# A change to a kernel

A Trainium2 kernel in Tile for eight cores. Each change is traced through the code before it is run; then its result is given, and at the end why.

## The inputs

From the reference program:

~~~python
kernel_name = 'mk_seq_postln_d1_jaxref_r8_4fed11'
~~~

The reference program's inputs, by name, type and shape, before any split over the cores:

~~~text
L0_attn_x: bfloat16 [4, 512, 256]
L0_attn_W_in: bfloat16 [256, 512]
L0_attn_conv_w: bfloat16 [256, 256, 4]
L0_attn_conv_b: bfloat16 [256]
L0_attn_W_x: bfloat16 [256, 160]
L0_attn_W_dt: bfloat16 [128, 256]
L0_attn_b_dt: bfloat16 [256]
L0_attn_A_log: bfloat16 [256, 16]
L0_attn_D: bfloat16 [256]
L0_attn_W_out: bfloat16 [256, 256]
L0_ffn_w_router: bfloat16 [256]
L0_ffn_wq: bfloat16 [256, 2048]
L0_ffn_bq: bfloat16 [2048]
L0_ffn_wk: bfloat16 [256, 1024]
L0_ffn_bk: bfloat16 [1024]
L0_ffn_wv: bfloat16 [256, 1024]
L0_ffn_bv: bfloat16 [1024]
L0_ffn_wo: bfloat16 [2048, 256]
L0_ffn_w_gate: bfloat16 [256, 1024]
L0_ffn_w_up: bfloat16 [256, 1024]
L0_ffn_w_down: bfloat16 [1024, 256]
L0_ffn_ln1_w: bfloat16 [256]
L0_ffn_ln2_w: bfloat16 [256]
~~~

## The kernel

This version passes the check below.

~~~python
import math
import numpy as np
import concourse.bass as bass
from concourse import mybir
from concourse.libnrt import PhysicalAddress, get_dma_mask_from_physical, logical_to_physical_core_id
F32, F16, BF, U32 = mybir.dt.float32, mybir.dt.float16, mybir.dt.bfloat16, mybir.dt.uint32
A = mybir.AluOpType
AF = mybir.ActivationFunctionType
X = mybir.AxisListType.X
EIGHT = ("core_a", "core_b", "hbm")
def input_shard_spec():
    return {
        "L0_attn_x": (("core_a", "core_b"), None, None),
        "L0_attn_W_dt": (None, "hbm"),
        "L0_attn_b_dt": ("hbm",),
        "L0_attn_A_log": ("hbm", None),
        "L0_attn_D": ("hbm",),
        "L0_ffn_wq": (None, EIGHT),
        "L0_ffn_bq": (EIGHT,),
        "L0_ffn_wk": (None, EIGHT),
        "L0_ffn_bk": (EIGHT,),
        "L0_ffn_wv": (None, EIGHT),
        "L0_ffn_bv": (EIGHT,),
    }
C_I, C_Z, C_IOTA, C_IOTB, C_TCOL, C_BAT, C_I2 = 0, 128, 376, 440, 504, 508, 516
C_END = 580
CH = [(0, 128), (128, 256), (384, 128)]
def _const16():
    p = np.arange(128)
    c = np.zeros((128, C_END), np.float32)
    c[:, C_I:C_I + 128] = np.eye(128)
    c[p, C_Z + 120 + p // 16] = 1.0
    c[:, C_IOTA:C_IOTA + 64] = np.arange(64)[None, :]
    c[:, C_IOTB:C_IOTB + 64] = 511 - 2 * np.arange(64)[None, :]
    c[:, C_TCOL:C_TCOL + 4] = p[:, None] + 128 * np.arange(4)[None, :]
    c[:, C_I2:C_I2 + 64] = (p[:, None] % 64 == np.arange(64)[None, :])
    c[:, C_BAT:C_BAT + 8] = 512 * (np.arange(8) // 2)[None, :]
    return c.astype(np.float16)
def _trig():
    inv = 1.0 / 10000.0 ** (np.arange(0, 128, 2, dtype=np.float32) / np.float32(128))
    ang = np.arange(512, dtype=np.float32)[:, None] * inv.astype(np.float32)
    return np.concatenate([np.cos(ang), np.cos(ang), np.sin(ang), np.sin(ang)], -1).astype(np.float16)
def kernel(tc, ins, outs):
    nc = tc.nc
    ve, sc, pe, gp, sp = nc.vector, nc.scalar, nc.tensor, nc.gpsimd, nc.sync
    out = outs[0][:, :, :].flatten_outer_dims()
    W = {k: ins[k][tuple(slice(None) for _ in ins[k].shape)] for k in ins}
    cst_d = nc.inline_tensor(_const16(), name="cst16")
    eye_d = nc.inline_tensor(np.eye(128, dtype=np.float32), name="eye32")
    trig_d = nc.inline_tensor(_trig(), name="trig16")
    ENG = mybir.EngineType
    with (
        tc.sbuf_pool(name="w", bufs=1) as wp,
        tc.sbuf_pool(name="t", bufs=2) as tp,
        tc.psum_pool(name="ps", bufs=1) as pp,
    ):
        def psum(tag, bufs):
            return pp.tile([128, 512], F32, tag=tag, bufs=bufs, name=f"ps_{tag}")
        def psA():
            return psum("A", 2)
        def psB():
            return psum("B", 4)
        def psO():
            return psum("O", 1)
        def T(shape, dt, name):
            return wp.tile(list(shape), dt, name=name)
        yall0 = T([128, 8, CH[0][1]], F16, "yall0")
        yp = {c: T([128, CH[c][1]], F16, f"yp{c}") for c in (1, 2)}
        ball = [T([128, 8, 128 if n_ == 128 else 256], BF, f"ball{c}") for c, (_, n_) in enumerate(CH)]
        xg = T([128, 8, 130], F16, "xg")
        aall = T([128, 8, 64], BF, "aall")
        fall = T([128, 2, 256], BF, "fall")
        xn = T([128, 4, 256], BF, "xn")
        cw = T([128, 2, 1024], BF, "cw")
        cst = T([128, C_END], F16, "cst")
        win = T([128, 2, 512], BF, "win")
        wx = T([128, 2, 160], BF, "wx")
        wdt = T([128, 128], BF, "wdt")
        wout = T([128, 2, 256], BF, "wout")
        rowsL = T([32, 128], BF, "rowsL")
        alog = T([128, 2, 16], BF, "alog")
        cbr = T([128, 256], BF, "cbr")
        bvr = T([128, 128], BF, "bvr")
        dbc = T([128, 128], BF, "dbc")
        I32 = T([128, 128], F32, "I32")
        wrb = T([128, 256], BF, "wrb")
        zz = T([128, 256], F16, "zz")
        ve.memset(zz[:], 0.0)
        bdr2 = T([128, 2, 2, 64], BF, "bdr2")
        ve.memset(cbr[:], 0.0)
        ve.memset(bdr2[:], 0.0)
        ve.memset(bvr[:], 0.0)
        onesr = T([128, 256], F16, "onesr")
        ve.memset(onesr[:], 1.0)
        ve.memset(rowsL[:], 0.0)
        cwv = W["L0_attn_conv_w"].rearrange("(h o) i k -> h o (i k)", h=2)
        xv = W["L0_attn_x"][0].rearrange("(i p) c -> p i c", p=128)
        winv = W["L0_attn_W_in"].rearrange("(h p) c -> p h c", p=128)
        sp.dma_start(out=cst[:, 0:C_I + 128], in_=cst_d[:, 0:C_I + 128])
        sc.dma_start(out=xn[:, 0, :], in_=xv[:, 0, :])
        sc.dma_start(out=cw[:, 0, :], in_=cwv[0])
        sp.dma_start(out=win[:, :, 0:256], in_=winv[:, :, 0:256])
        sp.dma_start(out=cw[:, 1, :], in_=cwv[1])
        sc.preload_act_table_set("natural_log_exp_and_others")
        for j in range(2):
            gp.dma_start(out=alog[64 * j:64 * j + 64], in_=W["L0_attn_A_log"].rearrange("(s p) n -> p s n", p=64))
        gp.dma_start(out=cbr[0:1, :], in_=W["L0_attn_conv_b"][None, :])
        gp.dma_start(out=bdr2[0:1], in_=W["L0_attn_b_dt"].rearrange("(z c) -> z c", z=2)[None, :, None, :].to_broadcast([1, 2, 2, 64]))
        sp.dma_start(out=xn[:, 1:3, :], in_=xv[:, 1:3, :])
        sp.dma_start(out=cst[:, C_I + 128:], in_=cst_d[:, C_I + 128:])
        sp.dma_start(out=wx[:], in_=W["L0_attn_W_x"].rearrange("(h p) c -> p h c", p=128))
        sp.dma_start(out=wdt[:], in_=W["L0_attn_W_dt"][:, :])
        sp.dma_start(out=dbc[:], in_=W["L0_attn_D"][None, :].to_broadcast([128, 128]))
        sp.dma_start(out=xn[:, 3, :], in_=xv[:, 3, :])
        sp.dma_start(out=win[:, :, 256:512], in_=winv[:, :, 256:512])
        sp.dma_start(out=wout[:], in_=W["L0_attn_W_out"].rearrange("(h p) c -> p h c", p=128))
        sp.dma_start(out=I32[:], in_=eye_d[:])
        sp.dma_start(out=wrb[:], in_=W["L0_ffn_w_router"][None, :].to_broadcast([128, 256]))
        row_src = [("L0_ffn_bq", 2), ("L0_ffn_bk", 1), ("L0_ffn_ln1_w", 2), ("L0_ffn_ln2_w", 2), ("L0_ffn_w_router", 2)]
        r0 = {}
        n = 0
        for name, k in row_src:
            r0[name] = n
            sp.dma_start(out=rowsL[n:n + k, :], in_=W[name].rearrange("(k c) -> k c", c=128))
            n += k
        sp.dma_start(out=bvr[0:1, :], in_=W["L0_ffn_bv"][None, :])
        G = T([128, 4, 512], F16, "G")
        sp.dma_start(out=G[:, :, 256:512], in_=trig_d.rearrange("(i p) c -> p i c", p=128))
        wqk = T([128, 2, 3, 128], BF, "wqk")
        wv_ = T([128, 2, 128], BF, "wv_")
        wo = T([128, 16, 256], BF, "wo")
        wg = T([128, 2, 1024], BF, "wg")
        wu = T([128, 2, 1024], BF, "wu")
        wd = T([128, 8, 256], BF, "wd")
        sp.dma_start(out=wqk[:, :, 0:2, :], in_=W["L0_ffn_wq"].rearrange("(h p) (a c) -> p h a c", p=128, a=2))
        sp.dma_start(out=wqk[:, :, 2, :], in_=W["L0_ffn_wk"].rearrange("(h p) c -> p h c", p=128))
        sp.dma_start(out=wv_[:], in_=W["L0_ffn_wv"].rearrange("(h p) c -> p h c", p=128))
        sp.dma_start(out=wo[:], in_=W["L0_ffn_wo"].rearrange("(j p) c -> p j c", p=128))
        sp.dma_start(out=wg[:], in_=W["L0_ffn_w_gate"].rearrange("(h p) c -> p h c", p=128))
        sp.dma_start(out=wu[:], in_=W["L0_ffn_w_up"].rearrange("(h p) c -> p h c", p=128))
        sp.dma_start(out=wd[:], in_=W["L0_ffn_w_down"].rearrange("(j p) c -> p j c", p=128))
        I16 = cst[:, C_I:C_I + 128]
        pid_v = ve.partition_id()
        half_v = ve.snap(pid_v % 2)
        pid_p = pe.partition_id()
        half_p = pe.snap(pid_p % 2)
        oth_p = pe.snap(1 - pid_p % 2)
        bat_p = pe.snap((pid_p // 2) * 2)
        pid_g = gp.partition_id()
        half_g = gp.snap(pid_g % 2)
        def const(v, name):
            t = T([128, 1], F32, name)
            gp.memset(t[:], v)
            return t
        eps5 = const(1e-5, "eps5")
        eps6 = const(1e-6, "eps6")
        epsr = const(1e-11, "epsr")
        epsb = const(2.5e-11, "epsb")
        ones16 = T([128, 128], F16, "ones16")
        gp.memset(ones16[:], 1.0)
        for c in (1, 2):
            gp.memset(yp[c][:], 0.0)
        gp.memset(fall[:], 0.0)
        cT = T([128, 2, 4, 256], F16, "cT")
        cwr = cw[:].rearrange("p h (i k) -> p h i k", k=4)
        E16 = T([128, 2048], F16, "E16")
        EA = T([128, 2048], BF, "EA")
        a32 = T([128, 2, 16], F32, "a32")
        ah = T([128, 2, 16], BF, "ah")
        D2 = T([128, 2, 512], F16, "D2")
        wdt2 = T([128, 2, 2, 64], BF, "wdt2")
        xs = T([128, 2, 512], F16, "xs")
        wxB = T([128, 2, 2, 128], F16, "wxB")
        diagD = T([128, 128], F16, "diagD")
        xT = T([128, 2, 512], BF, "xT")
        xcp = T([128, 2, 516], F16, "xcp")
        gp.memset(xcp[:, :, 0:3], 0.0)
        u = T([128, 2, 512], F16, "u")
        BC = T([128, 2, 512], F16, "BC")
        du = T([128, 512], F16, "du")
        sr = T([128, 512], F16, "sr")
        dAr = {k: [T([128, k, 512 // k + 2], F32, f"dA{k}_{j}") for j in range(4)] for k in (2, 4)}
        bur = {k: [T([128, k, 512 // k + 2], F16, f"bu{k}_{j}") for j in range(4)] for k in (2, 4)}
        HH = [T([128, 16, n_ + 2], F16, f"HH{c}") for c, (_, n_) in enumerate(CH)]
        st = T([128, 4, 6], F32, "st")
        mv = T([128, 4, 2], F32, "mv")
        ow = T([128, 4], F32, "ow")
        lv = T([128, 3, 4], F32, "lv")
        dl = T([128, 2, 4], F32, "dl")
        sg = T([128, 4], F32, "sg")
        nbg = T([128, 4], F32, "nbg")
        rstd = T([128, 4], F32, "rstd")
        rc = T([128, 2, 4], F32, "rc")
        junk = T([128, 4, 256], F32, "junk")
        score = T([128, 4], F32, "score")
        wrf = T([128, 256], F32, "wrf")
        sw = T([128, 1], F32, "sw")
        PX = T([128, 4, 32], F16, "PX")
        vecs = T([128, 32], F32, "vecs")
        vrot = T([128, 32], F32, "vrot")
        wrot = T([128, 2, 3, 128], BF, "wrot")
        rrot = T([32, 128], BF, "rrot")
        wrc = T([128, 2], F16, "wrc")
        iot = T([128, 2, 32], F16, "iot")
        iot4 = T([128, 4, 32], F16, "iot4")
        cnt = T([128, 4, 2], F32, "cnt")
        scale = 1.0 / math.sqrt(128.0)
        scr = T([128, 4], F16, "scr")
        tcol = T([128, 4], F16, "tcol")
        def vec(name, k=0):
            j = r0[name] + k
            return vecs[:, j:j + 1]
        def v2(ap, n):
            return ap[:, 0:2 * n].rearrange("p (h t) -> p h t", h=2)
        def evict(eng, dst, src):
            if eng is sc:
                sc.activation(dst, src, AF.Copy)
            else:
                ve.tensor_copy(dst, src)
        def warm(k, n):
            ps = psB()
            for _ in range(k):
                pe.matmul(ps[:, 0:n], zz[:, 0:128], zz[:, 0:n], start=True, stop=True)
        def conv_weights(oh):
            for ih in range(2):
                ps = psB()
                for k in range(4):
                    pe.matmul(ps[:, k * 128:(k + 1) * 128], cwr[:, oh, ih * 128:(ih + 1) * 128, k], I16, start=True, stop=True)
                evict(sc if ih == 0 else ve, cT[:, ih, :, oh * 128:(oh + 1) * 128], ps[:].rearrange("p (k o) -> p k o", k=4))
        def f1(c, eng, bank=psA):
            t0, n = CH[c]
            ps = bank()
            for h in range(2):
                for i in range(n // 128):
                    pe.matmul(ps[:, h * n + i * 128:h * n + (i + 1) * 128], xn[:, t0 // 128 + i, h * 128:(h + 1) * 128], I16, start=True, stop=True)
            evict(eng, xT[:, :, t0:t0 + n], v2(ps, n))
        def f2(c, bank=psA):
            t0, n = CH[c]
            ps = bank()
            for o in range(2):
                for h in range(2):
                    pe.matmul(ps[:, o * n:(o + 1) * n], win[:, h, o * 128:(o + 1) * 128], xT[:, h, t0:t0 + n], start=(h == 0), stop=(h == 1))
            return lambda eng: evict(eng, xcp[:, :, 3 + t0:3 + t0 + n], v2(ps, n))
        def conv_mms(c, ps):
            t0, n = CH[c]
            for o in range(2):
                first = True
                for h in range(2):
                    for k in range(4):
                        pe.matmul(ps[:, o * n:(o + 1) * n], cT[:, h, k, o * 128:(o + 1) * 128], xcp[:, h, t0 + k:t0 + k + n], start=first, stop=False)
                        first = False
                        yield
                pe.matmul(ps[:, o * n:(o + 1) * n], cbr[:, o * 128:(o + 1) * 128], onesr[:, 0:n], start=False, stop=True)
                yield
        def run(gen, k=99):
            for _ in range(k):
                if next(gen, 1):
                    return
        def silu_a(ps, w, tag):
            e = tp.tile([128, w], F32, tag=tag, name=tag)
            sc.activation(e[:], ps[:, 0:w], AF.Exp, scale=-1.0)
            sc.activation(e[:], e[:], AF.Ln, bias=1.0)
            sc.activation(e[:], e[:], AF.Exp, scale=-1.0)
            return e
        def f3u(c, ps, e):
            t0, n = CH[c]
            ve.tensor_tensor(u[:, :, t0:t0 + n], v2(ps, n), v2(e, n), A.mult)
            return lambda: sc.activation(xs[:, :, t0:t0 + n], v2(ps, n), AF.Copy)
        def f4(c, eng):
            t0, n = CH[c]
            sl = slice(t0, t0 + n)
            ps = psA()
            pb = (psB if c == 0 else psA)()[:, 0:2 * n]
            for h in range(2):
                pe.matmul(ps[:, 0:n], wx[:, h, 0:128], u[:, h, sl], start=(h == 0), stop=(h == 1))
            dt = tp.tile([128, 256], F16, tag="dt", name="dt")
            evict(eng, dt[:, 0:n], ps[:, 0:n])
            def bc_mm():
                for z in range(2):
                    for h in range(2):
                        pe.matmul(pb[:, z * n:(z + 1) * n], wxB[:, h, z, :], u[:, h, sl], start=(h == 0), stop=(h == 1))
            def wdt_mm():
                for z in range(2):
                    o = ps[:, z * n:(z + 1) * n]
                    pe.matmul(o, wdt2[:, z].rearrange("p j c -> p (j c)"), dt[:, 0:n], start=True, stop=False)
                    pe.matmul(o, bdr2[:, z].rearrange("p j c -> p (j c)"), onesr[:, 0:n], start=False, stop=True)
            p = tp.tile([128, 512], F32, tag="p", name="p")
            def softplus():
                sp_exp()
                sp_ln()
            def sp_exp():
                sc.activation(p[:, 0:2 * n], ps[:, 0:2 * n], AF.Exp)
            def sp_ln():
                sc.activation(p[:, 0:2 * n], p[:, 0:2 * n], AF.Ln, bias=1.0)
            def bc():
                sc.activation(BC[:, :, sl], pb.rearrange("p (h t) -> p h t", h=2), AF.Copy)
            def fin():
                ve.scalar_tensor_tensor(D2[:, :, sl], v2(p, n), 20.0, v2(ps, n), A.min, A.max)
                for z in range(2):
                    q = slice(64 * z, 64 * z + 64)
                    ve.tensor_tensor(du[q, sl], D2[q, z, sl], u[q, bass.ds(half_v, 1), sl].rearrange("p a t -> p (a t)"), A.mult)
            return bc_mm, wdt_mm, (sp_exp, sp_ln) if c == 1 else softplus, bc, fin
        def gate(t0, n):
            sl = slice(t0, t0 + n)
            ps = psA()
            for h in range(2):
                pe.matmul(ps[:, 0:n], win[:, h, bass.ds(half_p * 128 + 256, 128)], xT[:, h, sl], start=(h == 0), stop=(h == 1))
            e = silu_a(ps, n, f"eg{n}")
            return lambda: ve.tensor_tensor(sr[:, sl], ps[:, 0:n], e[:], A.mult)
        ybank = psum("Y", 1)
        units = []
        for c, (_, n_) in enumerate(CH):
            units += [(c, g, 512 // n_) for g in range(0, 16, 512 // n_)]
        first = {c: min(i for i, w in enumerate(units) if w[0] == c) for c in range(3)}
        pdu = {}
        dub_ = {}
        hcs = {}
        def ring(i):
            c, g0, k = units[i]
            return dAr[k][i % 4], bur[k][i % 4]
        def bcast(i):
            c, g0, k = units[i]
            t0, n = CH[c]
            sl = slice(t0, t0 + n)
            pd, pu = psB(), psB()
            pdu[i] = (pd, pu)
            for j in range(k):
                g = g0 + j
                pe.matmul(pd[:, j * n:(j + 1) * n], EA[:, g * 128:(g + 1) * 128], D2[:, g // 8, sl], start=True, stop=True)
            for j in range(k):
                g = g0 + j
                pe.matmul(pu[:, j * n:(j + 1) * n], E16[:, g * 128:(g + 1) * 128], du[:, sl], start=True, stop=True)
        on_pool = (3, 11)
        direct = (0, 1)
        def dub_act(i):
            pd, pu = pdu[i]
            if i in direct:
                dub_[i] = pu
            else:
                dub = tp.tile([128, 512], F16, tag="dub", bufs=4, name="dub")
                dub_[i] = dub
                sc.activation(dub[:], pu[:], AF.Copy)
        def da_act(i):
            c, g0, k = units[i]
            sc.activation(ring(i)[0][:, :, 2:], pdu[i][0][:].rearrange("p (j t) -> p j t", j=k), AF.Exp)
        def act(i):
            dub_act(i)
            da_act(i)
        def bu(i):
            c, g0, k = units[i]
            t0, n = CH[c]
            (gp if i in on_pool else ve).tensor_tensor(ring(i)[1][:, :, 2:], dub_[i][:].rearrange("p (j t) -> p j t", j=k),
                             BC[:, 0:1, t0:t0 + n].to_broadcast([128, k, n]), A.mult)
        def carry(i):
            c, g0, k = units[i]
            if c:
                gp.tensor_copy(ring(i)[1][:, :, 1], HH[c - 1][:, g0:g0 + k, CH[c - 1][1] + 1])
        def scan(i):
            c, g0, k = units[i]
            f = lambda ap: ap.rearrange("p j t -> p (j t)")
            dA, bu_ = ring(i)
            ve.tensor_tensor_scan(f(HH[c][:, g0:g0 + k, :]), f(dA[:]), f(bu_[:]), 0.0, A.mult, A.add)
        def hc(i, eng=None):
            c, g0, k = units[i]
            t0, n = CH[c]
            h = tp.tile([128, 512], F16, tag="hc", bufs=6, name="hc")
            hcs[i] = h
            (eng or gp).tensor_tensor(h[:].rearrange("p (j t) -> p j t", j=k), HH[c][:, g0:g0 + k, 2:],
                                      BC[:, 1:2, t0:t0 + n].to_broadcast([128, k, n]), A.mult)
        def nsum(i):
            c, g0, k = units[i]
            t0, n = CH[c]
            y = ybank[:, t0:t0 + n]
            if g0 == 0:
                pe.matmul(y, diagD[:], u[:, bass.ds(half_p, 1), t0:t0 + n].rearrange("p a t -> p (a t)"), start=True, stop=False)
            for j in range(k):
                g = g0 + j
                pe.matmul(y, cst[:, C_Z + 120 - 8 * g:C_Z + 248 - 8 * g], hcs[i][:, j * n:(j + 1) * n], start=False, stop=(g == 15))
        def fetch(i):
            bcast(i)
            act(i)
        def prep(i):
            bu(i)
            carry(i)
        def step(i, hc_eng=None, lag=4, ahead=2):
            if ahead and i + ahead < len(units):
                fetch(i + ahead)
                if i + ahead in on_pool:
                    prep(i + ahead)
            if i + 1 < len(units) and i + 1 not in on_pool:
                prep(i + 1)
            if i - lag >= 0:
                nsum(i - lag)
            scan(i)
            hc(i, hc_eng)
        def late_prep():
            ve.reduce_sum(sw[:], wrb[:], axis=X)
            gp.tensor_scalar(sw[:], sw[:], -1.0 / 256, None, A.mult)
            sc.activation(wrf[:], wrb[:], AF.Identity, bias=sw[:])
            gp.tensor_scalar(rrot[:, 0:64], rowsL[:, 64:128], -1.0, 1.0, A.mult, A.mult)
            gp.tensor_copy(rrot[:, 64:128], rowsL[:, 0:64])
            ps = psA()
            pe.matmul(ps[:, 0:32], rowsL[:], I16[0:32, 0:32], start=True, stop=True)
            pe.matmul(ps[:, 32:64], rrot[:], I16[0:32, 0:32], start=True, stop=True)
            sc.activation(vecs[:], ps[:, 0:32], AF.Copy)
            sc.activation(vrot[:], ps[:, 32:64], AF.Copy)
            j = r0["L0_ffn_bq"]
            gp.tensor_scalar(vecs[:, j:j + 2], vecs[:, j:j + 2], scale, None, A.mult)
            gp.tensor_scalar(vrot[:, j:j + 2], vrot[:, j:j + 2], scale, None, A.mult)
            gp.tensor_copy(wrc[:], vecs[:, r0["L0_ffn_w_router"]:r0["L0_ffn_w_router"] + 2])
            for z in range(2):
                gp.tensor_copy(iot[:, z, :], cst[:, bass.ds(half_g * 32 + (C_IOTB if z else C_IOTA), 32)])
            gp.tensor_tensor(tcol[:], cst[:, C_TCOL:C_TCOL + 4], cst[:, bass.ds(C_BAT + pid_g, 1)].to_broadcast([128, 4]), A.add)
            for t in range(4):
                gp.tensor_copy(iot4[:, t, :], iot[:, 0 if t in (0, 3) else 1, :])
        def late_prep2():
            sc.activation(wrot[:, :, :, 0:64], wqk[:, :, :, 64:128], AF.Copy, scale=-1.0)
            sc.activation(wrot[:, :, :, 64:128], wqk[:, :, :, 0:64], AF.Copy)
        shared = [yall0[:], yp[1][:], yp[2][:], ball[0][:], ball[1][:], ball[2][:], xg[:], aall[:], fall[:]]
        with tc.collective(replica_groups=[list(range(8))], sems=9, shared_outs=shared) as cc:
            S = cc.sems
            def p2p(body):
                for arm in tc.SwitchCoreId([ENG.Pool], n=256):
                    r = arm.logical % 8
                    par = arm.node_id_4 & 1
                    def send(dst, src, to, sem):
                        pd = logical_to_physical_core_id(arm.logical - r + to, par, trn_type="TRN2")
                        pa = PhysicalAddress.from_phys(pd)
                        cc.remote_dma(dst, src, remote_sem=sem, pid=pa.pnc, routing_id=pa.rid,
                                      dma_engine_mask=get_dma_mask_from_physical(arm.pa.phys, pd))
                    def inc(frm):
                        ps_ = logical_to_physical_core_id(arm.logical - r + frm, par, trn_type="TRN2")
                        return bin(get_dma_mask_from_physical(ps_, arm.pa.phys)).count("1")
                    body(r, send, inc)
            def make_yg(c):
                t0, n = CH[c]
                yg = T([128, n], F16, f"yg{c}")
                ve.tensor_tensor(yg[:], ybank[:, t0:t0 + n], sr[:, t0:t0 + n], A.mult)
                return yg
            def send_y0():
                yg = make_yg(0)
                i = cc.remote_dma_broadcast_einops(yall0[:], yg[:], remote_sem=S[0], repeat="R p f -> S p R f")
                cc.wait_inc(S[0], i, acquire=[yall0[:]])
            def swap_y(c):
                yg = make_yg(c)
                sem = {1: S[1], 2: S[5]}[c]
                def swap(r, send, inc):
                    send(yp[c][:], yg[:], r ^ 1, sem)
                    cc.wait_inc(sem, inc(r ^ 1), acquire=[yp[c][:]])
                p2p(swap)
                return yg
            pso = {}
            def post_pre(c):
                t0, n = CH[c]
                nt = n // 128
                tt = t0 // 128
                ps = psO() if c == 1 else psA()
                pso[c] = ps
                pe.matmul(ps[:, 0:nt * 256], I16, xn[:, tt:tt + nt, :].rearrange("p i f -> p (i f)"), start=True, stop=False)
                for i in range(nt):
                    o = ps[:, i * 256:(i + 1) * 256]
                    for h in range(2):
                        pe.matmul(o[:, h * 128:(h + 1) * 128], xs[:, h, t0 + i * 128:t0 + (i + 1) * 128], I16, start=False, stop=False)
            def post_y0():
                o = pso[0][:, 0:256]
                for h in range(2):
                    pe.matmul(o, yall0[:, bass.ds(bat_p + h, 1), :].rearrange("p a t -> p (a t)"), wout[:, h, :], start=False, stop=(h == 1))
            def post_y(c, y, which, last):
                nt = CH[c][1] // 128
                for i in range(nt):
                    pe.matmul(pso[c][:, i * 256:(i + 1) * 256], y[:, i * 128:(i + 1) * 128],
                              wout[:, bass.ds(which, 1), :].rearrange("p a f -> p (a f)"), start=False, stop=(last and i == nt - 1))
            def tiles(c):
                t0, n = CH[c]
                return [(t0 // 128 + i, pso[c][:, i * 256:(i + 1) * 256]) for i in range(n // 128)]
            def cols(c):
                t0, n = CH[c]
                return slice(t0 // 128, (t0 + n) // 128)
            def moments(c):
                for t, o in tiles(c):
                    ve.bn_stats(st[:, t, :], o)
                for t, o in tiles(c):
                    ve.bn_aggr(mv[:, t, :], st[:, t, :])
            def stats(cs_):
                cs = slice(cols(cs_[0]).start, cols(cs_[-1]).stop)
                sc.activation(lv[:, 0, cs], mv[:, cs, 1], AF.Ln, bias=eps5[:])
                sc.activation(rstd[:, cs], lv[:, 0, cs], AF.Exp, scale=-0.5)
                for c in cs_:
                    for t, o in tiles(c):
                        ve.tensor_tensor_reduce(out=junk[:, t], in0=o, in1=wrf[:], op0=A.mult, op1=A.add,
                                                accum_out=ow[:, t:t + 1], scale=1.0, scalar=0.0)
                ve.tensor_tensor(score[:, cs], ow[:, cs], rstd[:, cs], A.mult)
                sc.activation(lv[:, 1, cs], mv[:, cs, 1], AF.Ln, scale=1.0 + 1e-6, bias=epsr[:])
                sc.activation(sg[:, cs], lv[:, 1, cs], AF.Exp, scale=-0.5)
                ve.scalar_tensor_tensor(nbg[:, cs], mv[:, cs, 0], -1.0, sg[:, cs], A.mult, A.mult)
            def rows(c):
                for t, o in tiles(c):
                    sc.activation(G[:, t, 0:256], o, AF.Identity, scale=sg[:, t:t + 1], bias=nbg[:, t:t + 1])
            def row_factors():
                sc.activation(lv[:, 2, :], mv[:, :, 1], AF.Ln, scale=1.0 + 2.5e-6, bias=epsb[:])
                gp.tensor_tensor(dl[:, 0, :], lv[:, 0, :], lv[:, 1, :], A.subtract)
                gp.tensor_tensor(dl[:, 1, :], lv[:, 2, :], lv[:, 1, :], A.subtract)
                sc.activation(rc[:], dl[:], AF.Exp, scale=-0.5)
            def post_base(c):
                base = tp.tile([128, 2, 256], BF, tag="base", bufs=3, name="base")
                for i, (t, o) in enumerate(tiles(c)):
                    gp.tensor_scalar(base[:, i, :], G[:, t, 0:256], rc[:, 1, t:t + 1], 1.0, A.mult, A.mult)
                if CH[c][1] == 128:
                    mineb = tp.tile([128, 128], BF, tag="minebh", name="minebh")
                    gp.tensor_copy(mineb[:], base[:, 0, bass.ds(half_g * 128, 128)])
                else:
                    mineb = tp.tile([128, 256], BF, tag="mineb", name="mineb")
                    gp.tensor_copy(mineb[:], base[:, bass.ds(half_g, 1), :].rearrange("p a f -> p (a f)"))
                t0, n = CH[c]
                i = cc.remote_dma_broadcast_einops(ball[c][:], mineb[:], remote_sem=S[2 + c], repeat="R p f -> S p R f")
                cc.wait_inc(S[2 + c], i, acquire=[ball[c][:]])
            def store_base(c, after):
                def dma(o, i):
                    d = sp.dma_start(out=o, in_=i)
                    tc.add_manual_dep(d.ins, after.ins.name, mybir.DependencyInfo(mybir.DependencyClass.Sync, mybir.DependencyReason.DATA),
                                      reason="the stores start behind the exchange")
                t0, n = CH[c]
                ov = out.rearrange("(b t) f -> t b f", b=4)
                if n == 128:
                    dma(ov[t0:t0 + 128], ball[c][:].rearrange("p (b h) f -> p b (h f)", b=4))
                else:
                    for h in range(2):
                        dma(ov[t0 + h * 128:t0 + (h + 1) * 128], ball[c][:].rearrange("p (b h) f -> p h b f", b=4)[:, h])
            jk = T([128, 512], BF, "jk")
            jk2 = T([128, 512], BF, "jk2")
            P = T([128, 4, 32], F16, "P")
            rk = T([128, 4], F32, "rk")
            gp.memset(cnt[:], 0.0)
            def spread(bank, t):
                pe.matmul(bank[:, t * 128:(t + 1) * 128], score[:, t:t + 1].to_broadcast([128, 128]), I32[:], start=True, stop=True)
            def count(t, a, b, z):
                if t in (0, 3):
                    ve.tensor_scalar(jk[:, a:b], (psSa if a < 384 else psSc)[:, a:b], score[:, t:t + 1], 0.0, A.is_gt, A.add, accum_out=cnt[:, t, z:z + 1])
                else:
                    sc.activation(jk2[:, a:b], (psSb if a < 384 else psSd)[:, a:b], AF.Sign, scale=-1.0, bias=score[:, t:t + 1], accum_out=cnt[:, t, z:z + 1])
            fin = T([32, 256], BF, "fin")
            idx = T([128, 2], U32, "idx")
            def tail():
                psG, psT, psX = psB(), psB(), psA()
                for k in (2, 3, 0, 1):
                    for t in range(4):
                        dst = psG[:, k * 32:(k + 1) * 32] if k < 2 else psT[:, (k - 2) * 32:(k - 1) * 32]
                        pe.matmul(dst, G[:, t, k * 128:(k + 1) * 128], P[:, t, :], start=(t == 0), stop=(t == 3))
                for t in range(4):
                    pe.matmul(psT[0:32, 64:65], P[:, t, :], tcol[:, t:t + 1], start=(t == 0), stop=(t == 3))
                pay = T([128, 130], F16, "pay")
                gp.memset(pay[:, 128:130], 0.0)
                for h in range(2):
                    ve.tensor_scalar(pay[:, 32 * h:32 * h + 32], psG[:, 32 * h:32 * h + 32], vec("L0_ffn_ln1_w", h), None, A.mult)
                sc.activation(pay[:, 64:128], psT[:, 0:64], AF.Copy)
                sc.activation(pay[0:32, 128:129], psT[0:32, 64:65], AF.Copy)
                i = cc.remote_dma_broadcast_einops(xg[:], pay[:], remote_sem=S[6], repeat="R p f -> S p R f")
                cc.wait_inc(S[6], i, acquire=[xg[:]])
                row_factors()
                post_base(0)
                ve.tensor_tensor(PX[:], P[:], rc[:, 0, :, None].to_broadcast([128, 4, 32]), A.mult)
                warm(5, 256)
                for h in range(2):
                    for t in range(4):
                        pe.matmul(psX[:, h * 32:(h + 1) * 32], G[:, t, h * 128:(h + 1) * 128], PX[:, t, :], start=(t == 0), stop=(t == 3))
                xo = T([128, 2, 32], F16, "xo")
                ve.tensor_copy(xo[:].rearrange("p h t -> p (h t)"), psX[:, 0:64])
                gcol = T([128, 2], F32, "gcol")
                gc16 = T([128, 2], F16, "gc16")
                for q in range(4):
                    gp.tensor_copy(gcol[32 * q:32 * q + 32, :], xg[0:32, bass.ds(q, 2, step=4), 128])
                gp.tensor_copy(gc16[:], gcol[:])
                hT = [xg[:, :, 32 * h:32 * h + 32] for h in range(2)]
                cos = xg[:, :, 64:96]
                sin = xg[:, :, 96:128]
                cs2 = xg[:, :, 64:128].rearrange("p r (z s) -> p z r s", z=2)
                v3 = lambda ap: ap.rearrange("p (r s) -> p r s", r=8)
                v32 = lambda ap: ap.rearrange("p z (r s) -> p z r s", r=8)
                rope = T([128, 3, 256], F16, "rope")
                t1 = T([128, 3, 2, 256], F16, "t1")
                qb = T([128, 2, 2, 256], F16, "qb")
                hcc = T([128, 2, 256], F16, "hcc")
                mask = T([128, 2, 128], F16, "mask")
                gp.tensor_copy(hcc[:].rearrange("p h (r s) -> p h r s", r=8), xg[:, :, 0:64].rearrange("p r (h s) -> p h r s", h=2))
                proj = {}
                psm = psA()
                for a in (2, 0, 1):
                    ps = psB()
                    proj[a] = ps
                    for z, w in ((0, wqk), (1, wrot)):
                        for h in range(2):
                            pe.matmul(v3(ps[:, z * 256:(z + 1) * 256]), w[:, h, a, :], hT[h], start=(h == 0), stop=(h == 1))
                    if a == 0:
                        for j in range(2):
                            pe.matmul(psm[:, j * 128:(j + 1) * 128], gc16[:, j:j + 1].to_broadcast([128, 128]), I16, start=True, stop=True)
                    j = r0["L0_ffn_bq"] + a
                    if a < 2:
                        for z, b in ((0, vecs), (1, vrot)):
                            sc.activation(qb[:, a, z, :], ps[:, z * 256:(z + 1) * 256], AF.Identity, scale=scale, bias=b[:, j:j + 1])
                psv = psB()
                vt = T([128, 2, 128], BF, "vt")
                for i in range(2):
                    for h in range(2):
                        pe.matmul(psv[:, i * 128:(i + 1) * 128], hcc[:, h, i * 128:(i + 1) * 128], wv_[:, h, :], start=(h == 0), stop=False)
                    pe.matmul(psv[:, i * 128:(i + 1) * 128], onesr[:, 0:128], bvr[:], start=False, stop=True)
                sc.activation(vt[:].rearrange("p i f -> p (i f)"), psv[:, 0:256], AF.Copy)
                jk_ = r0["L0_ffn_bk"]
                ve.scalar_tensor_tensor(v3(t1[:, 2, 0, :]), v3(proj[2][:, 0:256]), vecs[:, jk_:jk_ + 1], cos, A.add, A.mult)
                ve.scalar_tensor_tensor(v3(t1[:, 2, 1, :]), v3(proj[2][:, 256:512]), vrot[:, jk_:jk_ + 1], sin, A.add, A.mult)
                ve.tensor_tensor(rope[:, 2, :], t1[:, 2, 0, :], t1[:, 2, 1, :], A.add)
                for a in range(2):
                    ve.tensor_tensor(v32(t1[:, a]), v32(qb[:, a]), cs2, A.mult)
                    if a == 0:
                        for j in range(2):
                            ve.tensor_scalar(mask[:, j, :], psm[:, j * 128:(j + 1) * 128], gcol[:, j:j + 1], -60000.0, A.is_gt, A.mult)
                gp.tensor_copy(idx[:], gcol[:])
                for c in (1, 2):
                    post_base(c)
                nmx = T([128, 4], BF, "nmx")
                pT = T([128, 2, 384], BF, "pT")
                attn = T([128, 8, 2, 32], BF, "attn")
                rs = T([128, 2, 256], F32, "rs")
                k_ = lambda i: rope[:, 2, i * 128:(i + 1) * 128]
                def qk(a):
                    ps = psB()
                    for z in range(2):
                        pe.matmul(ps[:, 0:128], t1[:, a, z, 0:128], k_(0), start=(z == 0), stop=False)
                    pe.matmul(ps[:, 0:128], I16, mask[:, 0, :], start=False, stop=True)
                    for z in range(2):
                        pe.matmul(ps[:, 128:384], t1[:, a, z, 128:256], rope[:, 2, :], start=(z == 0), stop=False)
                    pe.matmul(ps[:, 256:384], I16, mask[:, 1, :], start=False, stop=True)
                    ve.tensor_tensor(rope[:, a, :], t1[:, a, 0, :], t1[:, a, 1, :], A.add)
                    for i, (o, n_) in enumerate(((0, 128), (128, 256))):
                        ve.reduce_max(nmx[:, 2 * a + i:2 * a + i + 1], ps[:, o:o + n_], axis=X, negate=True)
                def kq(a):
                    ps = psB()
                    pe.matmul(ps[:, 0:256], k_(0), rope[:, a, :], start=True, stop=False)
                    pe.matmul(ps[:, 0:128], mask[:, 0, :], I16, start=False, stop=False)
                    pe.matmul(ps[:, 256:384], k_(1), rope[:, a, 128:256], start=False, stop=False)
                    pe.matmul(ps[:, 256:384], mask[:, 1, :], I16, start=False, stop=False)
                    return ps
                def soft(a, ps):
                    for o, qq in ((0, 0), (128, 1), (256, 1)):
                        pe.matmul(ps[:, o:o + 128], nmx[:, 2 * a + qq:2 * a + qq + 1].to_broadcast([128, 128]), I16, start=False, stop=(o == 256))
                    sc.activation(pT[:, a, :], ps[:, 0:384], AF.Exp)
                qk(0)
                qk(1)
                kq0 = kq(0)
                soft(0, kq0)
                kq1 = kq(1)
                soft(1, kq1)
                pv, pss = {}, {}
                for a in range(2):
                    pss[a] = psA()
                    for lhs0, lhs1, ps in ((ones16[:], ones16[:], pss[a]), (vt[:, 0, :], vt[:, 1, :], None)):
                        if ps is None:
                            ps = pv[a] = psB()
                        pe.matmul(ps[:, 0:256], lhs0, pT[:, a, 0:256], start=True, stop=False)
                        pe.matmul(ps[:, 128:256], lhs1, pT[:, a, 256:384], start=False, stop=True)
                    sc.activation(rs[:, a, :], pss[a][:, 0:256], AF.Ln)
                    sc.activation(rs[:, a, :], rs[:, a, :], AF.Exp, scale=-1.0)
                    ve.tensor_tensor(attn[:, :, a, :], pv[a][:, 0:256].rearrange("p (s t) -> p s t", s=8),
                                     rs[:, a, :].rearrange("p (s t) -> p s t", s=8), A.mult)
                i = cc.remote_dma_broadcast_einops(aall[:], attn[:].rearrange("p s a t -> p s (a t)"), remote_sem=S[7], rearrange="R p S f -> S p R f")
                cc.wait_inc(S[7], i, acquire=[aall[:]])
                warm(3, 256)
                psg = psA()
                for h in range(2):
                    pe.matmul(psg[0:32, 256:257], xo[:, h, :], wrc[:, h:h + 1], start=(h == 0), stop=(h == 1))
                for h in range(2):
                    pe.matmul(psg[0:32, h * 128:(h + 1) * 128], xo[:, h, :], I16, start=True, stop=True)
                gc = T([32, 2], F32, "gc")
                sc.activation(gc[:, 0:1], psg[0:32, 256:257], AF.Exp, scale=-1.0)
                sc.activation(gc[:, 0:1], gc[:, 0:1], AF.Ln, bias=1.0)
                sc.activation(gc[:, 0:1], gc[:, 0:1], AF.Exp, scale=-1.0)
                warm(9, 256)
                av = aall[:].rearrange("p r (a t) -> p (r a) t", a=2)
                psx = psB()
                for h in range(2):
                    pe.matmul(psx[:, h * 32:(h + 1) * 32], I16, xo[:, h, :], start=True, stop=False)
                    for j in range(16):
                        pe.matmul(psx[:, h * 32:(h + 1) * 32], wo[:, j, h * 128:(h + 1) * 128], av[:, j, :], start=False, stop=(j == 15))
                x1 = T([128, 64], F16, "x1")
                sq2 = T([128, 64], F16, "sq2")
                sq_ = sc.activation(sq2[:], psx[:, 0:64], AF.Square)
                ve.tensor_copy(x1[:], psx[:, 0:64])
                ps = psA()
                warm(3, 256)
                for h in range(2):
                    pe.matmul(ps[:, 0:32], ones16[:], sq2[:, h * 32:(h + 1) * 32], start=(h == 0), stop=(h == 1))
                warm(5, 256)
                r2 = T([128, 32], F32, "r2")
                sc.activation(r2[:], ps[:, 0:32], AF.Ln, scale=1.0 / 256, bias=eps6[:])
                sc.activation(r2[:], r2[:], AF.Exp, scale=-0.5)
                for c in range(3):
                    store_base(c, sq_)
                xw = T([128, 2, 32], F32, "xw")
                for h in range(2):
                    ve.tensor_scalar(xw[:, h, :], x1[:, h * 32:(h + 1) * 32], vec("L0_ffn_ln2_w", h), None, A.mult)
                h2 = T([128, 2, 32], BF, "h2")
                ve.tensor_tensor(h2[:], xw[:], r2[:, None, :].to_broadcast([128, 2, 32]), A.mult)
                ve.tensor_scalar(gc[:, 1:2], gc[:, 0:1], -1.0, 2.0, A.mult, A.add)
                v0 = T([32, 256], F32, "v0")
                ve.tensor_scalar(v0[:], psg[0:32, 0:256], gc[:, 1:2], None, A.mult)
                pg, pu = psB(), psB()
                for w, ps in ((wg, pg), (wu, pu)):
                    for j in range(8):
                        for h in range(2):
                            pe.matmul(ps[:, j * 32:(j + 1) * 32], w[:, h, j * 128:(j + 1) * 128], h2[:, h, :], start=(h == 0), stop=(h == 1))
                psF = psO()
                Fv = psF[0:32, 0:256]
                for h in range(2):
                    pe.matmul(psF[0:32, h * 128:(h + 1) * 128], x1[:, h * 32:(h + 1) * 32], I16, start=(h == 0), stop=False)
                eg = T([128, 256], F32, "eg")
                sc.activation(eg[:], pg[:, 0:256], AF.Exp, scale=-1.0)
                sc.activation(eg[:], eg[:], AF.Ln, bias=1.0)
                sc.activation(eg[:], eg[:], AF.Exp, scale=-1.0)
                gs = T([128, 256], F32, "gs")
                ve.tensor_copy(gs[:], pg[:, 0:256])
                ag = T([128, 256], F32, "ag")
                ve.tensor_tensor(ag[:], pu[:, 0:256], gs[:], A.mult)
                warm(9, 256)
                actm = T([128, 8, 32], BF, "actm")
                ve.tensor_tensor(actm[:].rearrange("p j t -> p (j t)"), ag[:], eg[:], A.mult)
                for j in range(8):
                    pe.matmul(Fv, actm[:, j, :], wd[:, j, :], start=False, stop=(j == 7))
                vv = T([32, 256], F32, "vv")
                ve.scalar_tensor_tensor(vv[:], Fv, gc[:, 0:1], v0[:], A.mult, A.add)
                fs = T([32, 6], F32, "fs")
                fm = T([32, 2], F32, "fm")
                ve.bn_stats(fs[:], vv[:])
                ve.bn_aggr(fm[:], fs[:])
                fr = T([32, 1], F32, "fr")
                sc.activation(fr[:], fm[:, 1:2], AF.Ln, bias=eps5[0:32, :])
                sc.activation(fr[:], fr[:], AF.Exp, scale=-0.5)
                ve.tensor_scalar(fin[:], vv[:], fm[:, 0:1], fr[:], A.subtract, A.mult)
            def selectors(eng, k, what):
                i3 = I16[:, k * 32:(k + 1) * 32, None].to_broadcast([128, 32, 16])
                for w in what:
                    if w == 2:
                        eng.tensor_copy(E16[:, k * 512:(k + 1) * 512].rearrange("p (a b) -> p a b", b=16), i3)
                    else:
                        i2 = cst[:, C_I2 + (k % 2) * 32:C_I2 + (k % 2) * 32 + 32, None].to_broadcast([128, 32, 16])
                        eng.tensor_tensor(EA[:, k * 512:(k + 1) * 512].rearrange("p (a b) -> p a b", b=16), i2,
                                          ah[:, k // 2:k // 2 + 1, :].to_broadcast([128, 32, 16]), A.mult)
            gp.tensor_copy(scr[:, 1:2], zz[:, bass.ds(half_g, 1)])
            for k in (4, 2):
                for j in range(4):
                    gp.memset(dAr[k][j][:, :, 0:2], 0.0)
                    gp.memset(bur[k][j][:, :, 0:2], 0.0)
            with tc.manual_schedule(engines={ENG.PE, ENG.DVE, ENG.Activation}):
                warm(10, 256)
                psw = psB()
                pe.matmul(psw[:, 0:1], zz[:, 0:128], zz[:, bass.ds(half_p, 1)], start=True, stop=True)
                warm(3, 256)
                ve.tensor_copy(scr[:, 0:1], zz[:, bass.ds(half_v, 1)])
                sc.activation(a32[:], alog[:], AF.Exp)
                f1(0, ve)
                conv_weights(0)
                x0c = f2(0)
                x0c(ve)
                warm(2, 256)
                conv_weights(1)
                f1(1, sc, psB)
                ps0 = psA()
                cv0 = conv_mms(0, ps0)
                run(cv0, 9)
                for j in range(2):
                    ve.tensor_copy(wdt2[:, :, j, :], wdt[:].rearrange("p (z c) -> p z c", z=2))
                ve.tensor_scalar(a32[:], a32[:], 1e30, -1.0, A.min, A.mult)
                ve.tensor_copy(ah[:], a32[:])
                ve.tensor_tensor(ah[64:128], a32[64:128], ah[64:128], A.subtract)
                selectors(gp, 0, (2,))
                for h in range(2):
                    gp.tensor_copy(wxB[:, h].rearrange("p z (a b) -> p z a b", b=16),
                                   wx[:, h, 128:160].rearrange("p (z b) -> p z b", z=2)[:, :, None, :].to_broadcast([128, 2, 8, 16]))
                selectors(gp, 1, (2, 0))
                gp.tensor_tensor(diagD[:], I16, dbc[:], A.mult)
                selectors(gp, 2, (2, 0))
                selectors(gp, 3, (2, 0))
                run(cv0)
                x1c = f2(1, psB)
                e0 = silu_a(ps0, 256, "e256")
                x1c(ve)
                f3u(0, ps0, e0)()
                ps1 = psO()
                cv1 = conv_mms(1, ps1)
                run(cv1, 2)
                bm0, wdt0, sp0, bc0, fin0 = f4(0, ve)
                selectors(ve, 0, (0,))
                run(cv1, 4)
                wdt0()
                sp0()
                bm0()
                bc0()
                fin0()
                run(cv1)
                e1 = tp.tile([128, 512], F32, tag="e512", name="e512")
                sc.activation(e1[:], ps1[:], AF.Exp, scale=-1.0)
                fetch(0)
                bu(0)
                sc.activation(e1[:], e1[:], AF.Ln, bias=1.0)
                sc.activation(e1[:], e1[:], AF.Exp, scale=-1.0)
                fetch(1)
                scan(0)
                hc(0)
                fetch(2)
                x1s = f3u(1, ps1, e1)
                bu(1)
                bu(2)
                bm1, wdt1, sp1, bc1, fin1 = f4(1, sc)
                bm1()
                bc1()
                scan(1)
                hc(1)
                wdt1()
                sp1[0]()
                bcast(3)
                dub_act(3)
                sp1[1]()
                da_act(3)
                x1s()
                scan(2)
                hc(2)
                bu(3)
                fin1()
                scan(3)
                hc(3)
                fetch(4)
                prep(4)
            with tc.manual_schedule(engines={ENG.PE}):
                f1(2, sc)
                fetch(5)
                x2c = f2(2)
                x2c(sc)
                step(4)
                ps2 = psA()
                run(conv_mms(2, ps2))
                e2 = silu_a(ps2, 256, "e256")
                x2s = f3u(2, ps2, e2)
                step(5)
                x2s()
                step(6)
                bm2, wd2, sp2, bc2, fin2 = f4(2, sc)
                bm2()
                step(7)
                wd2()
                sp2()
                bc2()
                fin2()
                step(8)
                g0 = gate(0, 384)
                step(9)
                g0()
                step(10)
                g1 = gate(384, 128)
                send_y0()
                g1()
                step(11, ve)
                fetch(14)
                prep(13)
                scan(12)
                hc(12)
                nsum(8)
                nsum(9)
                fetch(15)
                prep(14)
                scan(13)
                hc(13)
                nsum(10)
                nsum(11)
                yg1 = swap_y(1)
                post_pre(0)
                post_y0()
                nsum(12)
                late_prep()
                late_prep2()
                post_pre(1)
                post_pre(2)
                post_y(1, yg1, half_p, False)
            with tc.manual_schedule(engines={ENG.PE, ENG.DVE, ENG.Activation, ENG.Pool}):
                prep(15)
                scan(14)
                hc(14)
                nsum(13)
                scan(15)
                hc(15, ve)
                moments(0)
                nsum(14)
                nsum(15)
                yg2 = swap_y(2)
                post_y(2, yg2, half_p, False)
                stats((0,))
                post_y(1, yp[1], oth_p, True)
                moments(1)
                rows(0)
                warm(2, 256)
                post_y(2, yp[2], oth_p, True)
                moments(2)
                psSa, psSb, psSc, psSd = psB(), psB(), psB(), psB()
                spread(psSa, 0)
                spread(psSb, 0)
                warm(4, 256)
                stats((1, 2))
                for t in (1, 2):
                    spread(psSa, t)
                for t in (1, 2):
                    spread(psSb, t)
                rows(1)
                spread(psSc, 3)
                spread(psSd, 3)
                count(0, 0, 384, 0)
                count(1, 0, 384, 0)
                count(2, 0, 384, 0)
                count(3, 0, 384, 0)
                count(3, 384, 512, 1)
                count(0, 384, 512, 1)
                warm(8, 256)
                count(1, 384, 512, 1)
                count(2, 384, 512, 1)
                rows(2)
                ve.tensor_tensor(rk[:], cnt[:, :, 0], cnt[:, :, 1], A.add)
                ve.tensor_tensor(P[:], iot4[:], rk[:, :, None].to_broadcast([128, 4, 32]), A.is_equal)
                tail()
            def collect(r, send, inc):
                q = 32 * (r % 4)
                send(fall[q:q + 32, r // 4, :], fin[:], 0, S[8])
                if r == 0:
                    cc.wait_inc(S[8], sum(inc(k) for k in range(8)), acquire=[fall[:]])
            p2p(collect)
        scat = [gp.indirect_dma_start(out[:, :], bass.IndirectOffsetOnAxis(ap=idx[:, j:j + 1], axis=0), fall[:, j, :], None) for j in range(2)]
        tc.declare_no_dep(scat[1].ins, scat[0].ins, reason="the two scatters write different rows")
~~~

## The check

Each version is built for the chip and then run in the instruction-level simulator with its race detector on. The run must end, and the outputs must be finite and agree with the reference within bounds. A version can fail by a data race, a semaphore race, a deadlock, NaN or inf, wrong values, a read of memory that it has not written, or a refusal by the build. The simulator fills memory that was never written with NaN and refuses most reads of bytes that still belong to an earlier tile. Tile gives a tile its slot at its first write; tiles of one tag take their slots in the order in which the code first writes them, while other ready work may be reordered; a deadlock over slots is found when the kernel is built.

## Change 1, to the kernel above

~~~diff
--- before.py
+++ after.py
@@ -179,8 +179,8 @@
         BC = T([128, 2, 512], F16, "BC")
         du = T([128, 512], F16, "du")
         sr = T([128, 512], F16, "sr")
-        dAr = {k: [T([128, k, 512 // k + 2], F32, f"dA{k}_{j}") for j in range(4)] for k in (2, 4)}
-        bur = {k: [T([128, k, 512 // k + 2], F16, f"bu{k}_{j}") for j in range(4)] for k in (2, 4)}
+        dAr = {k: [T([128, k, 512 // k + 2], F32, f"dA{k}_{j}") for j in range(3)] for k in (2, 4)}
+        bur = {k: [T([128, k, 512 // k + 2], F16, f"bu{k}_{j}") for j in range(3)] for k in (2, 4)}
         HH = [T([128, 16, n_ + 2], F16, f"HH{c}") for c, (_, n_) in enumerate(CH)]
         st = T([128, 4, 6], F32, "st")
         mv = T([128, 4, 2], F32, "mv")
@@ -317,7 +317,7 @@
         hcs = {}
         def ring(i):
             c, g0, k = units[i]
-            return dAr[k][i % 4], bur[k][i % 4]
+            return dAr[k][i % 3], bur[k][i % 3]
         def bcast(i):
             c, g0, k = units[i]
             t0, n = CH[c]
@@ -330,7 +330,7 @@
             for j in range(k):
                 g = g0 + j
                 pe.matmul(pu[:, j * n:(j + 1) * n], E16[:, g * 128:(g + 1) * 128], du[:, sl], start=True, stop=True)
-        on_pool = (3, 11)
+        on_pool = (11,)
         direct = (0, 1)
         def dub_act(i):
             pd, pu = pdu[i]
@@ -745,7 +745,7 @@
                                           ah[:, k // 2:k // 2 + 1, :].to_broadcast([128, 32, 16]), A.mult)
             gp.tensor_copy(scr[:, 1:2], zz[:, bass.ds(half_g, 1)])
             for k in (4, 2):
-                for j in range(4):
+                for j in range(3):
                     gp.memset(dAr[k][j][:, :, 0:2], 0.0)
                     gp.memset(bur[k][j][:, :, 0:2], 0.0)
             with tc.manual_schedule(engines={ENG.PE, ENG.DVE, ENG.Activation}):
@@ -873,8 +873,6 @@
                 post_pre(0)
                 post_y0()
                 nsum(12)
-                late_prep()
-                late_prep2()
                 post_pre(1)
                 post_pre(2)
                 post_y(1, yg1, half_p, False)
@@ -882,6 +880,8 @@
                 prep(15)
                 scan(14)
                 hc(14)
+                late_prep()
+                late_prep2()
                 nsum(13)
                 scan(15)
                 hc(15, ve)
~~~

### Trace

1. Hunks in order.
 - `dAr`/`bur`: four tiles per `k` become three.
 - `ring(i)`: `i % 4` becomes `i % 3`.
 - `on_pool`: `(3, 11)` becomes `(11,)`, so `bu(3)` moves from gp to ve.
 - The zeroing loop runs over `range(3)`.
 - `late_prep()` and `late_prep2()` leave the spot after `nsum(12)`. This moves `psA()`, `vecs`, `vrot`, `wrf`, `iot4`, `tcol` and `wrot`.
 - The same two calls reappear after `hc(14)`, inside the block that fixes PE, DVE, Activation and Pool.

2. Ring depth. `units` gives 0-3 with k=4 (chunk 0), 4-11 with k=2 (chunk 1) and 12-15 with k=4 (chunk 2). Does a write reach a ring tile before its earlier scan is in the program?
 - First reuse: unit 3 takes slot 0 from unit 0. `da_act(3)` and `bu(3)` are written after `scan(0)`, so the tracked WAR points backwards.
 - Middle: `step(5)` runs `fetch(7)` into slot 1, last used by unit 4. `scan(4)` stood in `step(4)`.
 - Pool case: `step(9)` runs `fetch(11)` and `prep(11)` into slot 2, last used by unit 8 and scanned in `step(8)`.
 - Last: `fetch(15)` takes slot 0 from unit 12, and `scan(12)` precedes it. `prep(15)` comes later still.
 Three slots suffice, because the fetch distance is two.

3. Columns 0:2. Are they zero where needed? `for j in range(3)` covers every tile that `i % 3` can name. Unit 3 reuses `bur[4][0]` after unit 0, and neither runs a `gp.tensor_copy` in `carry`, since `if c:` is false. Column 1 is therefore still zero. Units 12-15 each rewrite column 1 in `carry`. Nothing stale gets in.

4. `bu(3)` on DVE. The order there is `scan(2)`, `bu(3)`, `fin1()`, `scan(3)`. Its input `dub` comes from `dub_act(3)`, earlier on ACT, and `BC` for chunk 0 from `bc0()`. Both operands are F16 in SBUF, which is legal for VectorE. In `step`, unit 3 is never named as `i + ahead` or `i + 1`, because the first step is `step(4)`. `bu(3)` is thus run once, by the explicit call.

5. The moved `late_prep`: do its readers still follow it? `wrf` is read in `stats((0,))`, `iot4` at `P`, and `vec(...)`, `wrot`, `wrc` and `tcol` in `tail()`. All stand after `hc(14)`, so no read of unwritten bytes arises.

6. It also takes PSUM: `ps = psA()`, where tag A has `bufs` 2. Which tiles hold tag A at the new place? `post_pre` takes `psO() if c == 1 else psA()`, so `pso[0]` and `pso[2]` are both tag A, and both are first written before the final block. In the old order the tag A writes ran g1's gate, `pso[0]`, the `late_prep` bank, `pso[2]`. The `late_prep` bank was freed by the two copies into `vecs` and `vrot`. In the new order they run gate, `pso[0]`, `pso[2]`, `late_prep` bank.

7. When can `late_prep`'s bank get a slot? It needs `pso[0]` or `pso[2]` released, which depends on all their accessors. For `pso[0]` these include `moments(0)`, the `tensor_tensor_reduce` in `stats((0,))`, and `sc.activation(G[:, t, 0:256], o, ...)` in `rows(0)`. For `pso[2]` they include `post_y(2, ...)`, `moments(2)` and `rows(2)`. Every one of these lies after `late_prep()`.

8. Could those readers overtake? The block is `manual_schedule(engines={ENG.PE, ENG.DVE, ENG.Activation, ENG.Pool})`, so ACT keeps code order. On ACT, `sc.activation(vecs[:], ps[:, 0:32], AF.Copy)` precedes `rows(0)`. That copy needs `pe.matmul(ps[:, 0:32], rowsL[:], ...)`, which needs the slot. The cycle is: matmul waits for the release of `pso[0]`, the release waits for `rows(0)` on ACT, `rows(0)` stands behind the `vecs` copy, and the copy waits for the matmul. For `pso[2]` the wait is longer still: PE holds `post_y(2, yg2, ...)` behind the same matmul.

9. Is another tag A slot free? `psA` passes 2, and the other banks belong to tags B (4), O (1) and Y (1), eight in all. Tag A cannot borrow from them, so the cycle stays closed.

10. Weighing. The three-slot ring, the zeroed columns and `bu(3)` on DVE all hold. The relocated `late_prep()` asks for a third tag A bank while both are held by tiles whose last readers are queued behind it on fixed-order engines. This does not depend on timing, and the build's slot search should meet it before anything runs. The forecast is a deadlock over PSUM slots.

Verdict before the run: it deadlocks (chance of passing: 3 in 100).

### Result

The version deadlocked.

~~~text
concourse.bass_interp.DeadlockException: Deadlock detected!
Tile ps_A_1357 (needed by I-1358, InstMatmult from kernel.py::403) is waiting for a slot of tag 'A' of pool 'ps' (bufs=2); all of that tag's slots are held by ps_A_1321, ps_A_1338.
If the tiles on a line above must be live at the same time, raise bufs= for their tag or give some of them another tag.
Core 0, ins I-1359, InstMatmult from kernel.py::404 deadlocked waiting for instruction I-1358, InstMatmult from kernel.py::403 to start in instruction I-1359
Core 0, ins I-1360, InstActivation from kernel.py::405 deadlocked waiting for instruction I-1358, InstMatmult from kernel.py::403 to complete in instruction I-1360
Core 0, ins I-1360, InstActivation from kernel.py::405 deadlocked waiting for instruction I-1359, InstMatmult from kernel.py::404 to complete in instruction I-1360
Core 0, ins I-1361, InstActivation from kernel.py::406 deadlocked waiting for instruction I-1359, InstMatmult from kernel.py::404 to complete in instruction I-1361
Core 0, ins I-1361, InstActivation from kernel.py::406 deadlocked waiting for instruction I-1360, InstActivation from kernel.py::405 to start in instruction I-1361
Core 0, ins I-1362, InstTensorScalarPtr from kernel.py::408 deadlocked waiting for instruction I-1360, InstActivation from kernel.py::405 to complete in instruction I-1362
Core 0, ins I-1363, InstTensorScalarPtr from kernel.py::409 deadlocked waiting for instruction I-1361, InstActivation from kernel.py::406 to complete in instruction I-1363
Core 0, ins I-1363, InstTensorScalarPtr from kernel.py::409 deadlocked waiting for instruction I-1362, InstTensorScalarPtr from kernel.py::408 to start in instruction I-1363
Core 0, ins I-1364, InstTensorCopy from kernel.py::410 deadlocked waiting for instruction I-1360, InstActivation from kernel.py::405 to complete in instruction I-1364
Core 0, ins I-1364, InstTensorCopy from kernel.py::
~~~

## Trying a fix

Steps 6 to 9 found it: ps_A_1357, needed by I-1358, is the bank of `late_prep`; the holders ps_A_1321 and ps_A_1338 are `pso[0]` and `pso[2]`; I-1360 is the `vecs` copy. The bank needs a tag whose older readers stand earlier: B, since `pso[1]` holds O.

~~~diff
--- before.py
+++ after.py
@@ -400,5 +400,5 @@
             gp.tensor_scalar(rrot[:, 0:64], rowsL[:, 64:128], -1.0, 1.0, A.mult, A.mult)
             gp.tensor_copy(rrot[:, 64:128], rowsL[:, 0:64])
-            ps = psA()
+            ps = psB()
             pe.matmul(ps[:, 0:32], rowsL[:], I16[0:32, 0:32], start=True, stop=True)
             pe.matmul(ps[:, 32:64], rrot[:], I16[0:32, 0:32], start=True, stop=True)
~~~

At the new place tag B's four slots hold the banks of units 14 and 15, whose readers `dub_act` and `da_act` all stand in `fetch(14)` and `fetch(15)`, earlier. The two copies free the new bank before `warm` and `psSa` to `psSd`, so four slots still suffice and PSUM stays at eight banks. The remaining risk is a second fault in the three-slot ring or in the calls' move into the fixed-order block; none shows in the code. Chance of passing: 92 in 100.

The patched version passed the check.

The run confirms that tag B has a slot for this bank at the new place and that no second fault stops the check; the patched version was not run on a chip. The patch cures the fault and keeps every part of the change. It gives up one B slot there until the two copies have read it. Calling `late_prep()` before `post_pre(2)` again would mend it too, but takes back that move.

## Why change 1 failed

A tile gets its slot at its first write, and the slot comes back only when all accessors of the older tile are done. A block that fixes an engine's order can therefore put that release behind the very write that waits for it. The slot count is in the code and the message; the release and ordering rules are Tile's.

In the passing kernel `late_prep()` came between `post_pre(0)` and `post_pre(2)`. It took the second slot of tag A, and its two copies freed that slot for `pso[2]`.

On a chip. The build stops while the instructions are being ordered, so no program exists and nothing reaches a chip.

The trace in hindsight. Steps 6 to 8 decided it. The message names the two holders only by number; the order of the tag A writes and their remaining readers tell which they are.

Step 3 gives a wrong reason: "neither runs a `gp.tensor_copy` in `carry`, since `if c:` is false". Units 0 and 3 never call `carry` at all; the code calls `bu(0)` and `bu(3)` alone. Its conclusion that column 1 stays zero still holds.

Recounted, the other slot numbers stand: unit 7 follows 4, 11 follows 8, 15 follows 12. The patched version keeps the three-slot ring and `bu(3)` on DVE and passed with them, though no run tested either alone.

To carry over. When a block that takes a PSUM tile moves under a fixed engine order, list the tiles of that tag already held at the new place. If they fill the tag's slots, check that all remaining accesses, reads and writes, of at least one can finish without waiting for the new tile's first write, whether through data, a slot, the tag's order of first writes, an engine's fixed order or otherwise. An access that stands later in the code is harmless when neither it, through data, a slot, the tag's order of first writes or otherwise, nor anything before it on its engine waits for that write.
